# A change to a kernel

A Trainium2 kernel in raw Bass. Each change is traced through the code before it is run; then its result is given, and at the end why.

## The inputs

The reference program's inputs, by name, type and shape:

~~~text
x: float32 [3125, 64]
src: int32 [100000]
dst: int32 [100000]
edge_attr_2: float32 [100000, 2]
L0_gnn_W1: float32 [64, 64]
L0_gnn_a_src1: float32 [64]
L0_gnn_a_dst1: float32 [64]
L0_gnn_b1: float32 [64]
L0_gnn_W2: float32 [64, 64]
L0_gnn_a_src2: float32 [64]
L0_gnn_a_dst2: float32 [64]
L0_gnn_b2: float32 [64]
L1_gnn_W_fc: float32 [64, 64]
L1_gnn_W_attn: float32 [1, 386]
L1_gnn_W_edge: float32 [2, 2]
L1_gnn_W_e2n: float32 [64, 2]
L1_gnn_W_m1: float32 [64, 64]
L1_gnn_W_m2: float32 [64, 64]
L2_gnn_Wk: float32 [2, 64, 64]
L2_gnn_bk: float32 [2, 64]
L2_gnn_Wq: float32 [2, 64, 64]
L2_gnn_bq: float32 [2, 64]
L2_gnn_Wv: float32 [2, 64, 64]
L2_gnn_bv: float32 [2, 64]
L2_gnn_Ws: float32 [2, 64, 64]
L2_gnn_bs: float32 [2, 64]
L2_gnn_bias: float32 [2, 64]
L2_gnn_gamma: float32 [2, 64]
L2_gnn_beta: float32 [2, 64]
L3_gnn_W1: float32 [64, 128]
L3_gnn_b1: float32 [64]
L3_gnn_W2: float32 [64, 64]
L3_gnn_b2: float32 [64]
~~~

## The kernel

This version passes the check below. Parts that the changes do not touch are left out, as marked.

~~~python
import concourse.bass as bass
from concourse import mybir
from contextlib import ExitStack
f32 = mybir.dt.float32
i32 = mybir.dt.int32
u32 = mybir.dt.uint32
bf16 = mybir.dt.bfloat16
ALU = mybir.AluOpType
ACT = mybir.ActivationFunctionType
AX = mybir.AxisListType
P = 128
N, E, D = 3125, 100000, 64
TILES = -(-N // P)
LASTN = N - (TILES - 1) * P
CHUNKS = -(-E // P)
LASTE = E - (CHUNKS - 1) * P
Q = 4
SPANS = -(-CHUNKS // Q)
U = 4
NG = -(-(SPANS + TILES - 1) // U) * U
KEPT = NG // 2
VB = -(-NG * Q // P)
VP = VB * P
REC = 6 * P
NF = 11
F_SRC, F_DREL, F_EREL, F_A0, F_A1, F_M, F_XW, F_SHI, F_W, F_SLO, F_S = range(NF)
WT = D + 1
WA = WT + 3
TW = [WT, WT, WT, 2 * D, 2 * D, D]
BIG = 1e30
LN_EPS = 1e-5
BN_EPS = 1e-5
class At:
    def __init__(self, c, i=None):
        self.c, self.i = c, i
    def times(self, m, a=0):
        return self.c * m + a if self.i is None else self.i * (m * U) + (self.c * m + a)
    def rounds(self, m, a=0):
        return (self.c // U) * m + a if self.i is None else self.i * m + ((self.c // U) * m + a)
    @property
    def slot(self):
        return self.c % U
    def par(self, n):
        return self.c % n
def steps(e, stages, count=NG):
    top = max(lag for lag, _ in stages)
    first = -(-(top + U) // U) * U
    def one(c, i=None):
        for lag, fn in stages:
            if i is not None or 0 <= c - lag < count:
                fn(At(c - lag, i))
    for s in range(first):
        one(s)
    rounds = (count - first) // U
    with e.Fori(0, rounds) as i:
        for k in range(U):
            one(first + k, i)
    for s in range(first + rounds * U, count + top):
        one(s)
def build(nc, A, out):
    ctx = ExitStack()
    with ctx, nc.allow_non_contiguous_dma(reason="small columns and transposed weights"):
        def sb(name, shape, dt=f32):
            return ctx.enter_context(nc.sbuf_tensor(name, shape, dt))
        def pb(name, shape, dt=f32):
            return ctx.enter_context(nc.psum_tensor(name, shape, dt))
        made = {}
        def sem(name):
            if name not in made:
                made[name] = ctx.enter_context(nc.semaphore(name))
            return made[name]
        class Own:
            def __init__(self, e, name):
                self.e, self.sem, self.n = e, sem(name), 0
            def done(self, ins):
                self.n += 1
                ins.then_inc(self.sem, 1)
            def wait(self):
                if self.n:
                    self.e.wait_ge(self.sem, self.n)
            def __call__(self, ins):
                self.done(ins)
                self.wait()
        def gate(e, who, s, val):
            if isinstance(val, int):
                if val > 0:
                    e.wait_ge(s, val)
            else:
                e.wait_ge(s, val)
                e.sem_inc(sem("passed_" + who), 1)
        def hold(e, s, val):
            if not isinstance(val, int) or val > 0:
                e.wait_ge(s, val)
        rec_d = nc.dram_tensor("rec_d", [CHUNKS + 1, REC], i32)
        rows_d = nc.dram_tensor("rows_d", [3, VP * P], bf16)
        tv_d = nc.dram_tensor("tv_d", [VB, P], i32)
        kept_d = nc.dram_tensor("kept_d", [KEPT, P, Q * WT], f32)
        tabs = [nc.dram_tensor(f"tab{k}_d", [TILES * P, w], f32) for k, w in enumerate(TW)]
        X = sb("X", [P, TILES, D])
        X1 = sb("X1", [P, TILES, D])
        TB = sb("TB", [P, TILES, 128])
        KF = sb("KF", [P, TILES, D])
        KS = sb("KS", [P, TILES, 3, D], bf16)
        ROOT = sb("ROOT", [P, TILES, D])
        ACC = sb("ACC", [P, TILES, WA])
        T1 = sb("T1", [P, TILES, D])
        T2 = sb("T2", [P, TILES, D])
        NV = sb("NV", [P, 8, TILES])
        XT = sb("XT", [D + 1, TILES * P])
        WAUG = [sb(f"WAUG{k}", [D + 1, w]) for k, w in enumerate([WT + 2] * 3 + [4 * D] * 2 + [2 * D])]
        WIN = sb("WIN", [D, 8, D])
        WTT = sb("WTT", [D, 6, D])
        W2T = sb("W2T", [D, D])
        AV = sb("AV", [D, 10])
        WE = sb("WE", [2, 2 + 1 + D])
        WES = sb("WES", [P, 2 + 2 * D])
        BIASR = sb("BIASR", [D + 1, 2, D])
        ROW = sb("ROW", [P, 7, D])
        UV = sb("UV", [P, 4, D])
        MU = sb("MU", [P, 2, D])
        MK = sb("MK", [P, 4, D])
        MK2 = sb("MK2", [P, 4, D])
        MK3 = sb("MK3", [P, 4, D])
        CONST = sb("CONST", [P, 1])
        BN = sb("BN", [P, 4, D])
        ident = sb("ident", [P, P])
        ones = sb("ones", [P, P])
        lastones = sb("lastones", [P, P])
        iotab = sb("iotab", [P, P], bf16)
        iotaf = sb("iotaf", [P, P])
        iopf = sb("iopf", [P, 1])
        FLD = sb("FLD", [P, NF, VP])
        TVR = sb("TVR", [1, VP], i32)
        AS = sb("AS", [P, TILES])
        ATB = sb("ATB", [P, 3, TILES], bf16)
        zeros = sb("zeros", [P, P])
        RSTV = sb("RSTV", [P, VB, P])
        ENDV = sb("ENDV", [P, VB, P])
        PM = sb("PM", [P, VB, P])
        SMK = sb("SMK", [P, VB, P])
        HASR = sb("HASR", [1, VP])
        HASE = sb("HASE", [1, VP])
        CINS = sb("CINS", [P, 2, VB])
        CNT = sb("CNT", [P, 2, TILES])
        prep = ExitStack()
        def tmp(name, shape, dt=f32):
            return prep.enter_context(nc.sbuf_tensor(name, shape, dt))
        ioi = tmp("ioi", [P, P], i32)
        iop = tmp("iop", [P, 1], i32)
        flat = lambda T: T[:, :, :].rearrange("p t d -> p (t d)")
        DST_I = flat(ROOT)[0:125, 0:E // 125].bitcast(i32)
        DST_F = flat(T1)[0:125, 0:E // 125]
        DST_J = flat(T2)[0:125, 0:E // 125]
        START = tmp("START", [P, 32])
        VT_F = tmp("VT_F", [P, 32])
        VT_I = tmp("VT_I", [P, 32], i32)
        VIO_I = tmp("VIO_I", [P, VB], i32)
        VIO = tmp("VIO", [P, VB])
        CMP = tmp("CMP", [P, VB, TILES - 1])
        TVP = tmp("TVP", [P, VB])
        TVPI = tmp("TVPI", [P, VB], i32)
        CVF = tmp("CVF", [P, VB])
        CVI = tmp("CVI", [P, VB], u32)
        RB = tmp("RB", [P, 3, VB, P], bf16)
        PADR = tmp("PADR", [1, REC + 1], i32)
        REC_S = flat(FLD)[:, 0:VB * REC].bitcast(i32).rearrange("p (v r) -> p v r", r=REC)
        VF = tmp("VF", [P, NF - 1, VB, P])
        prep.close()
        IDX = sb("IDX", [P, U, Q], u32)
        G = sb("G", [P, U, Q, 128])
        ROWB = sb("ROWB", [P, U, 2 * Q * P], bf16)
        OT = sb("OT", [P, 2, 2 * Q * P], bf16)
        OHC = sb("OHC", [P, 4, Q * P], bf16)
        OHN = OHC[:, 0:2, :].rearrange("p a (q i) -> p a q i", q=Q)
        RSTB = OHC[0:D, :, :]
        HIS = sb("HIS", [P, Q, TILES], bf16)
        THOT = sb("THOT", [P, 2, Q, TILES], bf16)
        PRD = sb("PRD", [P, Q, TILES])
        OEF = sb("OEF", [P, 2, Q * P])
        SO = sb("SO", [D, 2, Q * P])
        PR = sb("PR", [P, 2, Q, D])
        SG = sb("SG", [P, 2, Q, D])
        MSG = sb("MSG", [P, 2, Q, D])
        XS = MSG
        HT = sb("HT", [D, 2, Q * P])
        B = [pb(f"bank{k}", [P, 512]) for k in range(8)]
        block = ctx.enter_context(nc.Block())
        AP_ATT = ["L0a", "L0b", "L1"]
        x_t = A["x"]
        def tiled(ap):
            return ap.rearrange("(t p) w -> p t w", p=P)
        KINDS = ["A", "A", "A", "B", "B", "C"]
        NA_BEFORE = [0, 1, 2, 3, 3, 3]
        ROUNDS = NG // U
        def grp(n, g, per=1, a=0):
            return g.times(per, n * NG * per + per + a * per)
        def ring(n, g, per):
            return g.rounds(per, n * ROUNDS * per + per)
        GATP = [None, None, None, 0, 1, None]
        PREP = [None, None, None, 0, 1, 2]
        def rows_free(n, g, a):
            return {"A": ("picked", grp(n, g, a=a)), "B": ("msg_ready", grp(GATP[n] or 0, g, a=a)),
                    "C": ("pre_ready", grp(2, g, a=a))}[KINDS[n]]
        def direct(n, g):
            return KINDS[n] != "A" or g.c % 2 == 0
        def rows_in(n, g):
            if not direct(n, g):
                return f"kept_in{g.slot}", ring(n, g, 16)
            return f"rows_in{g.slot}", ring(n - 3 * (g.c % 2), g, 64)
        def idx_ready(n, g):
            return f"idx_ready{g.slot}", ring(n - 3 * (g.c % 2), g, 1)
        FILLS = [-(-(KEPT - s) // U) for s in range(U)]
        def ahead(n, g, per, a=0):
            return g.rounds(per, n * FILLS[g.slot] * per + per + a * per)
        def kept_all(e, n):
            for s in range(U):
                e.wait_ge(sem(f"kept_out{s}"), 16 * (n + 1) * FILLS[s])
        def pool_pass(e, n):
            w = TW[n]
            e.wait_ge(sem("table_written"), 16 * (n + 1))
            def fetch(g, done):
                for q in range(Q):
                    e.indirect_dma_start(
                        out=G[:, g.slot, q, 0:w], out_offset=None, in_=tabs[n][:, :],
                        in_offset=bass.IndirectOffsetOnAxis(ap=IDX[:, g.slot, q:q + 1], axis=0),
                    ).then_inc(sem(done), 16)
            def fetch_ahead(g):
                gate(e, "pool", sem("ahead_idx_ready"), g.times(1, n * KEPT + 1))
                gate(e, "pool", sem(f"kept_out{g.slot}"), ahead(n, g, 16, a=-1))
                fetch(g, f"ahead_in{g.slot}")
            def gather(g):
                if direct(n, g):
                    ready, val = idx_ready(n, g)
                    gate(e, "pool", sem(ready), val)
                    fetch(g, f"rows_in{g.slot}")
            if KINDS[n] == "A":
                steps(e, [(0, fetch_ahead)], KEPT)
                kept_all(e, n)
            steps(e, [(0, gather)])
        def act_ahead(e, n):
            def indices(g):
                gate(e, "act", sem(f"ahead_in{g.slot}"), ahead(n, g, 64, a=-1))
                e.activation(IDX[:, g.slot, :], FLD[:, F_SRC, bass.ds(g.times(2 * Q, Q), Q)], ACT.Copy)\
                    .then_inc(sem("ahead_idx_ready"), 1)
            def keep(g):
                gate(e, "act", sem(f"ahead_in{g.slot}"), ahead(n, g, 64))
                e.dma_start(kept_d[bass.ds(g.times(1), 1), :, :].rearrange("o p (q w) -> p (o q) w", q=Q),
                            G[:, g.slot, :, 0:WT]).then_inc(sem(f"kept_out{g.slot}"), 16)
            steps(e, [(3, keep), (0, indices)], KEPT)
            for s in range(U):
                e.wait_ge(sem(f"ahead_in{s}"), 64 * (n + 1) * FILLS[s])
        def sp_kept(e, n):
            kept_all(e, n)
            def load(g):
                if not direct(n, g):
                    gate(e, "sp", sem("picked"), grp(n, g, a=-U))
                    e.dma_start(G[:, g.slot, :, 0:WT],
                                kept_d[bass.ds(half(g), 1), :, :].rearrange("o p (q w) -> p (o q) w", q=Q))\
                        .then_inc(sem(f"kept_in{g.slot}"), 16)
            steps(e, [(0, load)])
        def sp_stream(e, n):
            w = 2 if KINDS[n] == "A" else 1
            def load(g):
                gate(e, "sp", sem("ohT_ready"), grp(n, g, a=-U))
                at = bass.ds(g.times(Q * P), Q * P)
                e.dma_start(ROWB[:, g.slot, 0:w * Q * P].rearrange("p (r i) -> p r i", r=w),
                            rows_d[0:w, at].unsqueeze(0).to_broadcast([P, w, Q * P])).then_inc(sem(f"row_in{g.slot}"), 16)
                if KINDS[n] == "C":
                    gate(e, "sp", sem("scanned"), grp(0, g, a=-U))
                    e.dma_start(RSTB[:, g.slot, :].unsqueeze(1),
                                rows_d[2:3, at].unsqueeze(0).to_broadcast([D, 1, Q * P])).then_inc(sem(f"reset_in{g.slot}"), 16)
            steps(e, [(0, load)])
        def dve_hot(e, n):
            w = 2 * Q * P if KINDS[n] == "A" else Q * P
            used = ("scores_on_pe", n) if KINDS[n] == "A" else ("spread_on_pe", PREP[n])
            def hot(g):
                gate(e, "dve", sem(used[0]), grp(used[1], g, a=-2))
                hold(e, sem(f"row_in{g.slot}"), ring(n, g, 16))
                e.tensor_scalar(OT[:, g.par(2), 0:w], ROWB[:, g.slot, 0:w], iopf[:, :], None, ALU.is_equal)\
                    .then_inc(sem("ohT_ready"), 1)
            return hot
        def half(g):
            return g.c // 2 if g.i is None else g.i * (U // 2) + g.c // 2
        def tile_of(e, g):
            return e.value_load(TVR[0:1, bass.ds(g.times(Q), 1)], min_val=0, max_val=TILES - 1)
        def pe_scores(e, n):
            e.wait_ge(sem("parts_ready"), n + 1)
            def fn(g):
                bank = B[g.par(2)]
                t = tile_of(e, g)
                gate(e, "pe", sem("ohT_ready"), grp(n, g))
                gate(e, "pe", sem("score_read"), grp(n, g, a=-2))
                for q in range(Q):
                    cand = bank[:, TILES * q:TILES * (q + 1)]
                    for k in range(3):
                        e.matmul(cand, OT[:, g.par(2), (Q + q) * P:(Q + q + 1) * P], ATB[:, k, :], start=(k == 0), stop=False)
                    for k in range(3):
                        mm = e.matmul(cand, OT[:, g.par(2), q * P:(q + 1) * P],
                                      KS[:, bass.ds(t, 1), k, 0:1].rearrange("p a o -> p (a o)").to_broadcast([P, TILES]),
                                      start=False, stop=(k == 2))
                mm.then_inc(sem("scores_on_pe"), 1)
            def count(g):
                gate(e, "pe", sem("counts_hot"), grp(n, g))
                first, last = g.i is None and g.c == 0, g.i is None and g.c == NG - 1
                for q in range(Q):
                    mm = e.matmul(B[2][:, 0:TILES], OHN[:, g.par(2), q, :], THOT[:, g.par(2), q, :],
                                  start=(first and q == 0), stop=(last and q == Q - 1))
                mm.then_inc(sem("counted"), 1)
            steps(e, [(0, fn), (2, count)] if n < 2 else [(0, fn)])
        def dve_scores(e, v, n):
            if n == 1:
                e.wait_ge(sem("tiles_in"), 16)
                v(e.tensor_copy(FLD[:, F_M, :], FLD[:, F_W, :].bitcast(i32)))
            def hot_counts(g):
                place, tile = [(F_SLO, F_SHI), (F_DREL, F_M)][n]
                vs = bass.ds(g.times(Q), Q)
                gate(e, "dve", sem("counted"), grp(n, g, a=-2))
                e.tensor_tensor(OHN[:, g.par(2), :, :], FLD[:, place, vs].unsqueeze(2).to_broadcast([P, Q, P]),
                                iotaf[:, :].unsqueeze(1).to_broadcast([P, Q, P]), ALU.is_equal)
                e.tensor_tensor(THOT[:, g.par(2), :, :], FLD[:, tile, vs].unsqueeze(2).to_broadcast([P, Q, TILES]),
                                iotaf[:, 0:TILES].unsqueeze(1).to_broadcast([P, Q, TILES]), ALU.is_equal)\
                    .then_inc(sem("counts_hot"), 1)
            def own_tile(g):
                vs = bass.ds(g.times(Q), Q)
                e.tensor_tensor(HIS[:, :, :], FLD[:, F_SHI, vs].unsqueeze(2).to_broadcast([P, Q, TILES]),
                                iotaf[:, 0:TILES].unsqueeze(1).to_broadcast([P, Q, TILES]), ALU.is_equal).then_inc(sem("tile_hot"), 1)
                gate(e, "dve", sem("scores_on_pe"), grp(n, g))
                hold(e, sem("tile_hot"), grp(n, g))
                e.tensor_tensor(PRD[:, :, :], B[g.par(2)][:, 0:TILES * Q].rearrange("p (q t) -> p q t", q=Q),
                                HIS[:, :, :], ALU.mult).then_inc(sem("score_read"), 1)
                hold(e, sem("score_read"), grp(n, g))
                e.tensor_reduce(FLD[:, F_S, vs], PRD[:, :, :], AX.X, ALU.add)
            steps(e, [(0, dve_hot(e, n)), (1, own_tile), (1, hot_counts)] if n < 2 else [(0, dve_hot(e, n)), (1, own_tile)])
            if n < 2:
                e.wait_ge(sem("counted"), (n + 1) * NG)
# ... lines 336 to 338 left out
        SV = ROOT[:, :, :].rearrange("p t d -> p (t d)")[:, 0:VP].rearrange("p (k i) -> p k i", k=VB)
        FV = T1[:, :, :].rearrange("p t d -> p (t d)")[:, 0:VP].rearrange("p (k i) -> p k i", k=VB)
        MV = T2[:, :, :].rearrange("p t d -> p (t d)")[:, 0:VP].rearrange("p (k i) -> p k i", k=VB)
        LASTR = XT[0:1, 0:VP]
        CARRY = XT[0:1, VP:2 * VP + 1]
        HALVES = [(0, 4), (4, VB)]
        def turn_blocks(e, src, b0, name):
            for h, (k0, k1) in enumerate(HALVES):
                for k in range(k0, k1):
                    mm = e.transpose(B[b0 + h][:, (k - k0) * P:(k - k0 + 1) * P], src(k), ident[:, :])
            mm.then_inc(sem(name), 1)
        def row_out(e, src, name):
            for h, (k0, k1) in enumerate(HALVES):
                for k in range(k0, k1):
                    mm = e.transpose(B[4 + h][0:1, (k - k0) * P:(k - k0 + 1) * P], src(k), ident[:, :])
            mm.then_inc(sem(name), 1)
        def row_in(e, src, name):
            for k in range(VB):
                mm = e.transpose(B[6][:, k:k + 1], src(k), ident[0:1, 0:1])
            mm.then_inc(sem(name), 1)
        def pe_segments(e, n):
            e.wait_ge(sem("scores_ready"), n + 1)
            turn_blocks(e, lambda k: FLD[:, F_S, k * P:(k + 1) * P], 2, "scores_turned")
            e.wait_ge(sem("prefix_done"), n + 1)
            row_out(e, lambda k: FV[:, k, P - 1:P], "prefix_row")
            e.wait_ge(sem("prefix_carry"), n + 1)
            row_in(e, lambda k: CARRY[:, k * P:(k + 1) * P], "prefix_cols")
            e.wait_ge(sem("suffix_done"), n + 1)
            row_out(e, lambda k: MV[:, k, 0:1], "suffix_row")
            e.wait_ge(sem("suffix_carry"), n + 1)
            row_in(e, lambda k: CARRY[:, 1 + k * P:1 + (k + 1) * P], "suffix_cols")
            e.wait_ge(sem("maxima_done"), n + 1)
            turn_blocks(e, lambda k: MV[:, k, :], 0, "maxima_turned")
            e.wait_ge(sem("weights_done"), n + 1)
            turn_blocks(e, lambda k: SV[:, k, :], 2, "weights_back")
        def act_segments(e, n):
            e.wait_ge(sem("scores_turned"), n + 1)
            for h, (k0, k1) in enumerate(HALVES):
                mm = e.activation(SV[:, k0:k1, :].rearrange("p k i -> p (k i)"), B[2 + h][:, 0:(k1 - k0) * P], ACT.Copy)
            mm.then_inc(sem("scores_in_rows"), 1)
            e.wait_ge(sem("exponents_done"), n + 1)
            e.activation(SV, FV, ACT.Exp).then_inc(sem("weights_done"), 1)
            e.wait_ge(sem("maxima_turned"), n + 1)
            for h, (k0, k1) in enumerate(HALVES):
                e.activation(FLD[:, F_M, k0 * P:k1 * P], B[h][:, 0:(k1 - k0) * P], ACT.Copy)
            e.wait_ge(sem("weights_back"), n + 1)
            for h, (k0, k1) in enumerate(HALVES):
                mm = e.activation(FLD[:, F_W, k0 * P:k1 * P], B[2 + h][:, 0:(k1 - k0) * P], ACT.Copy)
            mm.then_inc(sem("attention_ready"), 1)
        def dve_segments(e, v, n):
            slope = [0.2, 0.2, 0.01][n]
            s = FLD[:, F_S, :]
            v(e.tensor_tensor(s, s, FLD[:, F_XW, :], ALU.add))
            v(e.scalar_tensor_tensor(out=s, in0=s, scalar=slope, in1=s, op0=ALU.mult, op1=ALU.max))
            e.sem_inc(sem("scores_ready"), 1)
# ... lines 394 to 400 left out
            v(e.tensor_copy(LASTR[:, 4 * P:VP], B[5][0:1, 0:VP - 4 * P]))
            e.tensor_tensor_scan(CARRY[:, 1:VP + 1], HASR[:, :], LASTR, -BIG, ALU.add, ALU.max).then_inc(sem("prefix_carry"), 1)
            e.wait_ge(sem("prefix_cols"), n + 1)
            v(e.tensor_copy(CINS[:, 0, :], B[6][:, 0:VB]))
            v(e.tensor_tensor(MV, PM[:, :, :], CINS[:, 0, :].unsqueeze(2).to_broadcast([P, VB, P]), ALU.add))
            v(e.tensor_tensor(FV, MV, FV, ALU.max))
            for k in range(VB):
                sc = e.tensor_tensor_scan(MV[:, k, ::-1], ENDV[:, k, ::-1], FV[:, k, ::-1], -BIG, ALU.add, ALU.max)
            sc.then_inc(sem("suffix_done"), 1)
            e.wait_ge(sem("suffix_row"), n + 1)
            e.memset(CARRY[:, VP:VP + 1], -BIG)
            e.tensor_copy(LASTR[:, 0:4 * P], B[4][0:1, :])
            v(e.tensor_copy(LASTR[:, 4 * P:VP], B[5][0:1, 0:VP - 4 * P]))
            e.tensor_tensor_scan(XT[0:1, 2 * VP - 1:VP - 1:-1], HASE[:, ::-1], XT[0:1, VP - 1::-1], -BIG, ALU.add, ALU.max)\
                .then_inc(sem("suffix_carry"), 1)
            e.wait_ge(sem("suffix_cols"), n + 1)
            v(e.tensor_copy(CINS[:, 1, :], B[6][:, 0:VB]))
            v(e.tensor_tensor(FV, SMK[:, :, :], CINS[:, 1, :].unsqueeze(2).to_broadcast([P, VB, P]), ALU.add))
            v(e.tensor_tensor(MV, MV, FV, ALU.max))
            e.sem_inc(sem("maxima_done"), 1)
            v(e.tensor_tensor(FV, SV, MV, ALU.subtract))
            e.sem_inc(sem("exponents_done"), 1)
            e.wait_ge(sem("attention_ready"), n + 1)
        MLP = [B[1], B[7]]
        def pe_spread(e, n, bank):
            def fn(g):
                t = tile_of(e, g)
                gate(e, "pe", sem("ohT_ready"), grp(n, g))
                gate(e, "pe", sem("pre_ready"), grp(PREP[n], g, a=-1))
                for q in range(Q):
                    for k in range(3):
                        mm = e.matmul(bank[:, q * D:(q + 1) * D], OT[:, g.par(2), q * P:(q + 1) * P],
                                      KS[:, bass.ds(t, 1), k, :].rearrange("p a w -> p (a w)"),
                                      start=(k == 0), stop=(k == 2))
                mm.then_inc(sem("spread_on_pe"), 1)
            return fn
        def pe_pick(e, n, w, src, ready):
            def fn(g):
                gate(e, "pe", sem(ready[0]), grp(ready[1], g))
                gate(e, "pe", sem("ohF_ready"), grp(n, g))
                gate(e, "pe", sem("sums_added"), grp(n, g, a=-2))
                for q in range(Q):
                    mm = e.matmul(B[5 + g.par(2)][:, 0:w], OEF[:, g.par(2), q * P:(q + 1) * P], src(g, q),
                                  start=(q == 0), stop=(q == Q - 1))
                mm.then_inc(sem("picked"), 1)
            return fn
        def pe_pass(e, n):
            kind = KINDS[n]
            if kind == "A":
                steps(e, [(0, pe_pick(e, n, WA, lambda g, q: G[:, g.slot, q, 0:WA], ("rows_whole", n)))])
                return
            e.wait_ge(sem("parts_ready"), n + 1)
            if kind == "B":
                steps(e, [(0, pe_spread(e, n, B[0])),
                          (1, pe_pick(e, n, D, lambda g, q: MSG[:, g.par(2), q, :], ("msg_ready", GATP[n])))])
            else:
                def turn(g):
                    gate(e, "pe", sem("hidden_ready"), grp(0, g))
                    gate(e, "pe", sem("hT_copied"), grp(0, g, a=-2))
                    for q in range(Q):
                        mm = e.transpose(B[2 + g.par(2)][0:D, q * P:(q + 1) * P], SG[:, g.par(2), q, :], ident[:, :])
                    mm.then_inc(sem("hT_on_pe"), 1)
                def mlp(g):
                    gate(e, "pe", sem("hT_copied"), grp(0, g))
                    gate(e, "pe", sem("scanned"), grp(0, g, a=-2))
                    e.matmul(MLP[g.par(2)][0:D, :], W2T[:, :], HT[:, g.par(2), :], start=True, stop=True).then_inc(sem("mlp_on_pe"), 1)
                def back(g):
                    gate(e, "pe", sem("scanned"), grp(0, g))
                    gate(e, "pe", sem("ends_copied"), grp(0, g, a=-1))
                    for q in range(Q):
                        mm = e.transpose(B[4][:, q * D:(q + 1) * D], SO[:, g.par(2), q * P:(q + 1) * P], ident[0:D, 0:D])
                    mm.then_inc(sem("back_on_pe"), 1)
                steps(e, [(3, mlp), (0, pe_spread(e, n, B[0])), (2, turn), (4, back),
                          (5, pe_pick(e, n, D, lambda g, q: XS[:, g.par(2), q, :], ("ends_copied", 0)))])
        def act_indices(e, n):
            def fn(g):
                if direct(n, g):
                    free, val = rows_free(n, g, -U)
                    gate(e, "act", sem(free), val)
                    e.activation(IDX[:, g.slot, :], FLD[:, F_SRC, bass.ds(g.times(Q), Q)], ACT.Copy)\
                        .then_inc(sem(idx_ready(n, g)[0]), 1)
            return fn
        def act_pass(e, n):
            kind = KINDS[n]
            if kind == "A":
                def join(g):
                    ready, val = rows_in(n, g)
                    gate(e, "act", sem(ready), val)
                    e.activation(G[:, g.slot, :, WT:WA],
                                 FLD[:, F_A0:F_M + 1, bass.ds(g.times(Q), Q)].rearrange("p f v -> p v f"), ACT.Copy)\
                        .then_inc(sem("rows_whole"), 1)
                steps(e, [(3, join), (0, act_indices(e, n))])
            elif kind == "B":
                def gates(g):
                    gate(e, "act", sem("pre_ready"), grp(PREP[n], g))
                    gate(e, "act", sem("msg_ready"), grp(GATP[n], g, a=-2))
                    e.activation(SG[:, g.par(2), :, :], PR[:, g.par(2), :, :], ACT.Sigmoid).then_inc(sem("gate_ready"), 1)
                steps(e, [(0, act_indices(e, n)), (3, gates)])
            else:
                def hidden(g):
                    gate(e, "act", sem("pre_ready"), grp(2, g))
                    gate(e, "act", sem("hT_on_pe"), grp(0, g, a=-2))
                    e.activation(SG[:, g.par(2), :, :], PR[:, g.par(2), :, :], ACT.Relu).then_inc(sem("hidden_ready"), 1)
                def hT(g):
                    gate(e, "act", sem("hT_on_pe"), grp(0, g))
                    gate(e, "act", sem("mlp_on_pe"), grp(0, g, a=-2))
                    e.activation(HT[:, g.par(2), :], B[2 + g.par(2)][0:D, :], ACT.Copy).then_inc(sem("hT_copied"), 1)
                def ends(g):
                    gate(e, "act", sem("back_on_pe"), grp(0, g))
                    gate(e, "act", sem("picked"), grp(n, g, a=-2))
                    e.activation(XS[:, g.par(2), :, :], B[4][:, 0:Q * D].rearrange("p (a w) -> p a w", a=Q), ACT.Copy)\
                        .then_inc(sem("ends_copied"), 1)
                steps(e, [(0, act_indices(e, n)), (4, hidden), (5, hT), (7, ends)])
        def dve_add(e, n, w):
            def fn(g):
                t = tile_of(e, g)
                gate(e, "dve", sem("picked"), grp(n, g))
                hold(e, sem("sums_added"), grp(n, g, a=-1))
                e.tensor_tensor(ACC[:, bass.ds(t, 1), 0:w], ACC[:, bass.ds(t, 1), 0:w],
                                B[5 + g.par(2)][:, 0:w].unsqueeze(1), ALU.add).then_inc(sem("sums_added"), 1)
            return fn
        def one_hots(e, g, field, weight=None):
            for q in range(Q):
                vq = bass.ds(g.times(Q, q), 1)
                oh = e.tensor_scalar(OEF[:, g.par(2), q * P:(q + 1) * P], iotab[:, :], FLD[:, field, vq],
                                     None if weight is None else FLD[:, weight, vq], ALU.is_equal,
                                     *([] if weight is None else [ALU.mult]))
            oh.then_inc(sem("ohF_ready"), 1)
        def dve_pass(e, n):
            kind = KINDS[n]
            if kind == "A":
                def weigh(g):
                    gate(e, "dve", sem("picked"), grp(n, g, a=-2))
                    one_hots(e, g, F_DREL, F_W)
                steps(e, [(0, weigh), (1, dve_add(e, n, WA))])
                return
            def pre(g):
                ready, val = rows_in(n, g)
                gate(e, "dve", sem(ready), val)
                if kind == "B":
                    gate(e, "dve", sem("gate_ready"), grp(GATP[n], g, a=-2))
                else:
                    gate(e, "dve", sem("hidden_ready"), grp(0, g, a=-2))
                hold(e, sem("spread_on_pe"), grp(PREP[n], g))
                e.tensor_tensor(PR[:, g.par(2), :, :], B[0][:, 0:Q * D].rearrange("p (q d) -> p q d", q=Q),
                                G[:, g.slot, :, 0:D], ALU.add).then_inc(sem("pre_ready"), 1)
            if kind == "B":
                def msg(g):
                    gate(e, "dve", sem("picked"), grp(n, g, a=-2))
                    one_hots(e, g, F_DREL)
                    hold(e, sem("gate_ready"), grp(GATP[n], g))
                    e.tensor_tensor(MSG[:, g.par(2), :, :], SG[:, g.par(2), :, :], G[:, g.slot, :, D:2 * D],
                                    ALU.mult).then_inc(sem("msg_ready"), 1)
                steps(e, [(0, dve_hot(e, n)), (2, msg), (1, pre), (3, dve_add(e, n, D))])
            else:
                def scan(g):
                    p, o = g.par(2), 1 - g.par(2)
                    gate(e, "dve", sem("picked"), grp(n, g, a=-2))
                    one_hots(e, g, F_EREL)
                    gate(e, "dve", sem(f"reset_in{g.slot}"), ring(0, g, 16))
                    gate(e, "dve", sem("mlp_on_pe"), grp(0, g))
                    gate(e, "dve", sem("back_on_pe"), grp(0, g, a=-2))
                    if g.i is None and g.c == 0:
                        init = -BIG
                    else:
                        init = SO[:, o, Q * P - 1:Q * P]
                        hold(e, sem("scanned"), grp(0, g, a=-1))
                    e.tensor_tensor_scan(SO[:, p, :], RSTB[:, g.slot, :], MLP[g.par(2)][0:D, :], init, ALU.add, ALU.max)\
                        .then_inc(sem("scanned"), 1)
                steps(e, [(0, dve_hot(e, n)), (4, scan), (1, pre), (6, dve_add(e, n, D))])
        FULL = CHUNKS - 1
        def sp_prep(e):
            dst = A["dst"]
            x_in = sem("x_in")
            e.dma_start(DST_I, dst.rearrange("(p i) -> p i", p=125)).then_inc(sem("dst_in"), 16)
            e.wait_ge(sem("cleared"), 1)
            e.dma_start(X[:, 0:TILES - 1, :], x_t[0:(TILES - 1) * P, :].rearrange("(t p) w -> p t w", p=P)).then_inc(x_in, 16)
            e.dma_start(X[0:LASTN, TILES - 1, :], x_t[(TILES - 1) * P:N, :]).then_inc(x_in, 16)
            w_in = sem("weights_in")
            n = [0]
            def load(o, i):
                e.dma_start(o, i).then_inc(w_in, 16)
                n[0] += 16
            for c, nm in enumerate(["L0_gnn_W1", "L0_gnn_W2", "L1_gnn_W_fc", "L1_gnn_W_m1", "L1_gnn_W_m2"]):
                load(WIN[:, c, :], A[nm])
            load(WIN[:, 5:7, :].rearrange("o c d -> o (c d)"), A["L3_gnn_W1"])
            load(WIN[:, 7, :], A["L3_gnn_W2"])
            for c, nm in enumerate(["L0_gnn_a_src1", "L0_gnn_a_dst1", "L0_gnn_a_src2", "L0_gnn_a_dst2"]):
                load(AV[:, c:c + 1], A[nm].unsqueeze(1))
            wat = A["L1_gnn_W_attn"]
            for c in range(6):
                load(AV[:, 4 + c:5 + c], wat[0:1, c * D:(c + 1) * D].rearrange("a o -> o a"))
            load(WE[:, 0:2], A["L1_gnn_W_edge"])
            load(WE[:, 2:3], wat[0:1, 6 * D:6 * D + 2].rearrange("a o -> o a"))
            load(WE[:, 3:3 + D], A["L1_gnn_W_e2n"].rearrange("o j -> j o"))
            for l in range(2):
                for c, nm in enumerate("qvks"):
                    load(WAUG[3 + l][0:D, c * D:(c + 1) * D], A["L2_gnn_W" + nm][l, :, :])
                    load(WAUG[3 + l][D:D + 1, c * D:(c + 1) * D], A["L2_gnn_b" + nm][l:l + 1, :])
                load(BIASR[D:D + 1, l, :], A["L2_gnn_bias"][l:l + 1, :])
            load(WAUG[5][D:D + 1, D:2 * D], A["L3_gnn_b1"].unsqueeze(0))
            for c, ap in enumerate([A["L0_gnn_b1"].unsqueeze(0), A["L0_gnn_b2"].unsqueeze(0), A["L2_gnn_gamma"][0:1, :],
                                    A["L2_gnn_gamma"][1:2, :], A["L2_gnn_beta"][0:1, :], A["L2_gnn_beta"][1:2, :],
                                    A["L3_gnn_b2"].unsqueeze(0)]):
                load(ROW[:, c, :], ap.to_broadcast([P, D]))
            assert n[0] == 16 * WEIGHT_LOADS, n[0] // 16
        WEIGHT_LOADS = 5 + 2 + 4 + 6 + 3 + 2 * 9 + 1 + 7
# ... lines 608 to 611 left out
            def put(o, i):
                e.dma_start(o, i).then_inc(done, 16)
                n[0] += 16
# ... lines 615 to 642 left out
        RECORD_PUTS = 20
# ... lines 644 to 656 left out
        def dve_prep(e, v):
# ... lines 658 to 660 left out
            e.memset(zeros[:, :], 0.0)
            e.memset(FLD[:, F_XW, :], 0.0)
            e.memset(FLD[:, F_S, :], 0.0)
            for k in range(3):
                e.memset(WAUG[k][:, D:WT], 0.0)
# ... lines 666 to 672 left out
            e.wait_ge(sem("iota_done"), 1)
            e.tensor_copy(iotab[:, :], ioi[:, :])
            e.tensor_copy(iotaf[:, :], ioi[:, :])
            e.tensor_copy(VIO[:, :], VIO_I[:, :])
            v(e.tensor_copy(iopf[:, :], iop[:, :]))
            v(e.tensor_scalar(ident[:, :], iotaf[:, :], iopf[:, :], None, ALU.is_equal))
            v(e.tensor_scalar(lastones[:, :], ones[:, :], iopf[:, :], float(LASTN), ALU.mult, ALU.mult))
            v(e.tensor_scalar(lastones[:, :], lastones[:, :], float(LASTN * LASTN), None, ALU.is_lt))
# ... lines 681 to 701 left out
            e.wait_ge(sem("records_in"), 16 * VB)
            f = lambda k: VF[:, k, :, :]
            rec = lambda k: REC_S[:, :, k * P:(k + 1) * P]
            tv = TVP[:, :].unsqueeze(2).to_broadcast([P, VB, P])
            HII = REC_S[:, :, 2 * P:3 * P]
            e.tensor_copy(f(F_SRC), rec(0))
            e.tensor_copy(f(F_DREL), rec(1))
            e.tensor_copy(f(F_M), rec(2))
            e.tensor_copy(f(F_EREL), rec(3))
            e.tensor_copy(f(F_A0), REC_S[:, :, 4 * P:6 * P].bitcast(f32).rearrange("p v (k a) -> p v k a", a=2)[:, :, :, 0])
            v(e.tensor_copy(f(F_A1), REC_S[:, :, 4 * P:6 * P].bitcast(f32).rearrange("p v (k a) -> p v k a", a=2)[:, :, :, 1]))
            e.tensor_tensor(f(F_M), f(F_DREL), f(F_M), ALU.not_equal)
            e.tensor_tensor(f(F_EREL), f(F_DREL), f(F_EREL), ALU.is_equal)
            v(e.tensor_scalar(HII, f(F_SRC), -(P / 2 - 0.5), 1.0 / P, ALU.add, ALU.mult))
            v(e.tensor_copy(f(F_SHI), HII))
# ... lines 717 to 719 left out
            v(e.tensor_tensor(f(F_DREL), f(F_DREL), f(F_W), ALU.add))
            e.tensor_scalar(ENDV[:, :, :], f(F_EREL), 0.0, -BIG, ALU.is_equal, ALU.mult)
            v(e.scalar_tensor_tensor(out=f(F_EREL), in0=f(F_EREL), scalar=20000.0, in1=f(F_DREL), op0=ALU.mult, op1=ALU.add))
            e.tensor_scalar(RSTV[:, :, :], f(F_M), -BIG, None, ALU.mult)
# ... lines 724 to 737 left out
            for fl in FIELDS:
                for b0 in range(0, VB, 4):
                    e.wait_ge(sem("fields_on_pe"), r + 1)
                    w = min(4, VB - b0) * P
                    e.tensor_copy(FLD[:, fl, b0 * P:b0 * P + w], B[r % 2][:, 0:w]).then_inc(sem("fields_copied"), 1)
                    r += 1
            for k, row in enumerate([HASR, HASE]):
# ... lines 745 to 764 left out
        FIELDS = [F_SRC, F_DREL, F_EREL, F_A0, F_A1, F_SHI, F_SLO]
# ... lines 766 to 797 left out
        WIDE = [WT + 2] * 3 + [4 * D] * 2 + [2 * D]
        PER = [512 // w for w in WIDE]
        PROJ = [-(-TILES // k) for k in PER]
        PBASE = [sum(PROJ[:k]) for k in range(7)]
        TURNS = -(-TILES // 4)
        XIN = [X, X1, X, X, X1, X]
# ... lines 804 to 822 left out
        def act_project(e, n):
            for k in range(TURNS):
                e.wait_ge(sem("xT_on_pe"), n * TURNS + k + 1)
                w = (min(4 * k + 4, TILES) - 4 * k) * P
                e.activation(XT[0:D, k * 4 * P:k * 4 * P + w], B[k % 2][0:D, 0:w], ACT.Copy).then_inc(sem("xT_copied"), 1)
        def dve_project(e, v, n):
            for k in range(PROJ[n]):
# ... lines 830 to 832 left out
                if KINDS[n] == "A":
                    e.tensor_copy(TB[:, t0:t1, 0:WT], bank[:, :, 0:WT])
                    e.tensor_copy(AS[:, t0:t1], bank[:, :, WT])
                    e.tensor_copy(KF[:, t0:t1, 0:1], bank[:, :, WT + 1:WT + 2]).then_inc(sem("proj_copied"), 1)
                elif KINDS[n] == "B":
                    e.tensor_copy(TB[:, t0:t1, :], bank[:, :, 0:2 * D])
                    e.tensor_copy(KF[:, t0:t1, :], bank[:, :, 2 * D:3 * D])
                    e.tensor_copy(ROOT[:, t0:t1, :], bank[:, :, 3 * D:4 * D]).then_inc(sem("proj_copied"), 1)
                else:
                    e.tensor_copy(TB[:, t0:t1, 0:D], bank[:, :, 0:D])
                    e.tensor_copy(KF[:, t0:t1, :], bank[:, :, D:2 * D]).then_inc(sem("proj_copied"), 1)
            e.wait_ge(sem("proj_copied"), PBASE[n + 1])
            if n == 2:
# ... lines 846 to 862 left out
            if n == 2:
                e.tensor_scalar(FLD[:, F_XW, :], FLD[:, F_A0, :], WES[:, 0:1], None, ALU.mult).then_inc(sem("edge_term"), 1)
                e.wait_ge(sem("edge_term"), 1)
                e.scalar_tensor_tensor(out=FLD[:, F_XW, :], in0=FLD[:, F_A1, :], scalar=WES[:, 1:2], in1=FLD[:, F_XW, :],
# ... lines 867 to 869 left out
        def sp_table(e, n):
            w = TW[n]
            e.wait_ge(sem("proj_copied"), PBASE[n + 1])
            e.dma_start(tiled(tabs[n][:, :]), TB[:, :, 0:w]).then_inc(sem("table_written"), 16)
            e.wait_ge(sem("table_written"), 16 * (n + 1))
        def sums_pe(e, src, bank, o, masked):
            for t in range(TILES):
                lhs = lastones if masked and t == TILES - 1 else ones
                mm = e.matmul(bank[:, o:o + D], lhs[:, :], src[:, t, :], start=(t == 0), stop=(t == TILES - 1))
            mm.then_inc(sem("summed"), 1)
        def per_node(ap):
            return ap.unsqueeze(2).to_broadcast([P, TILES, D])
        def per_feat(ap):
            return ap.unsqueeze(1).to_broadcast([P, TILES, D])
        Z = TB[:, :, 0:D]
        def pe_moments(e):
            for s in range(2):
                e.wait_ge(sem("weighted_z"), s + 1)
                sums_pe(e, T1, B[4], s * D, False)
            for s in range(2):
                e.wait_ge(sem("powers_z"), s + 1)
                sums_pe(e, T2, B[5], (2 * s) * D, False)
                sums_pe(e, T1, B[5], (2 * s + 1) * D, False)
# ... lines 893 to 921 left out
        def act_moments(e):
            e.wait_ge(sem("moments_in"), 1)
            a = MK2[:, :, :].rearrange("p (s k) d -> p s k d", k=2)
            e.activation(a[:, :, 0, :], a[:, :, 0, :], ACT.Sqrt)
            e.activation(a[:, :, 1, :], a[:, :, 1, :], ACT.Ln).then_inc(sem("log_done"), 1)
            e.wait_ge(sem("log_done"), 1)
            e.activation(a[:, :, 1, :], a[:, :, 1, :], ACT.Exp, scale=1.0 / 3).then_inc(sem("roots_done"), 1)
        def layernorm(e, v, last_n):
            v(e.tensor_tensor(T1[:, :, :], T1[:, :, :], X[:, :, :], ALU.add))
            v(e.tensor_reduce(NV[:, 0, :], T1[:, :, :], AX.X, ALU.add))
            v(e.tensor_scalar(NV[:, 0, :], NV[:, 0, :], 1.0 / D, None, ALU.mult))
            v(e.tensor_tensor(T1[:, :, :], T1[:, :, :], per_node(NV[:, 0, :]), ALU.subtract))
            v(e.tensor_tensor(T2[:, :, :], T1[:, :, :], T1[:, :, :], ALU.mult))
            v(e.tensor_reduce(NV[:, 1, :], T2[:, :, :], AX.X, ALU.add))
            v(e.tensor_scalar(NV[:, 1, :], NV[:, 1, :], 1.0 / D, LN_EPS, ALU.mult, ALU.add))
            e.sem_inc(sem("ln_var"), 1)
            e.wait_ge(sem("ln_root"), last_n + 1)
            v(e.reciprocal(NV[:, 3, :], NV[:, 2, :]))
            v(e.tensor_tensor(X[:, :, :], T1[:, :, :], per_node(NV[:, 3, :]), ALU.mult))
        def act_layernorm(e, k):
            e.wait_ge(sem("ln_var"), k + 1)
            e.activation(NV[:, 2, :], NV[:, 1, :], ACT.Sqrt).then_inc(sem("ln_root"), 1)
        def dve_finish(e, v, n):
            e.wait_ge(sem("sums_added"), (n + 1) * NG)
            nv = lambda k: NV[:, k, :]
            if n < 2:
# ... lines 948 to 1011 left out
        def pe_finish(e, n):
            if n in (3, 4):
                e.wait_ge(sem("bn_in"), n - 2)
                sums_pe(e, T1, B[4], 0, True)
                e.wait_ge(sem("bn_sq"), n - 2)
                sums_pe(e, T2, B[5], 0, True)
        def act_finish(e, n):
            if n < 2:
                e.wait_ge(sem("self_in"), n + 1)
                e.activation(NV[:, 6, :], NV[:, 4, :], ACT.Exp)
                e.activation(NV[:, 7, :], NV[:, 5, :], ACT.Exp).then_inc(sem("self_out"), 1)
            if n in (3, 4):
                e.wait_ge(sem("bn_var"), n - 2)
                e.activation(BN[:, 2, :], BN[:, 1, :], ACT.Sqrt).then_inc(sem("bn_root"), 1)
            if n in (1, 2, 4, 5):
                act_layernorm(e, {1: 0, 2: 1, 4: 2, 5: 3}[n])
        @block.gpsimd
        def _(e):
            pool_prep(e)
            for n in range(6):
                pool_pass(e, n)
# ... lines 1033 to 1052 left out
        def _(e):
            pe_prep(e)
            e.wait_ge(sem("walk_in"), 16)
            for n in range(6):
                pe_project(e, n)
                if n == 2:
                    pe_moments(e)
                if KINDS[n] == "A":
                    pe_scores(e, n)
                    pe_segments(e, n)
                pe_pass(e, n)
                pe_finish(e, n)
        @block.scalar
        def _(e):
            act_prep(e)
            for n in range(6):
                act_project(e, n)
                if n == 2:
                    act_moments(e)
                if KINDS[n] == "A":
                    act_ahead(e, n)
                    act_segments(e, n)
                act_pass(e, n)
                act_finish(e, n)
# ... lines 1077 to 1090 left out
_INS = ["x", "src", "dst", "edge_attr_2", "L0_gnn_W1", "L0_gnn_a_src1", "L0_gnn_a_dst1", "L0_gnn_b1", "L0_gnn_W2",
# ... lines 1092 to 1095 left out
def kernel(**inputs):
# ... lines 1097 to 1102 left out
    for name in _INS:
        a = _np.ascontiguousarray(inputs[name])
        arrays[f"in_{name}"] = a
        args[name] = nc.dram_tensor(f"in_{name}", a.shape, _mybir.dt.from_np(a.dtype), kind="ExternalInput").ap()
    result = nc.dram_tensor("out_0", (N, D), _mybir.dt.float32, kind="ExternalOutput").ap()
# ... lines 1108 to 1111 left out
~~~

## The check

Each version is built for the chip and then run in the instruction-level simulator with its race detector on. The run must end, and the outputs must be finite and agree with the reference within bounds. A version can fail by a data race, a semaphore race, a deadlock, NaN or inf, wrong values, a read of memory that it has not written, or a refusal by the build. The simulator fills memory that was never written with NaN and refuses most reads of bytes that still belong to an earlier tile. The race detector takes semaphore waits and drains, with what follows from them, as order. Queue order serves between TensorE's matmuls and transposes, except in the row-tile case below; on another engine it does not order a compute instruction's write after an earlier compute instruction's read, whatever the distance. It also counts as data races, when nothing orders them, two engines on one PSUM bank and 32-partition quadrant, reads included; two matmuls from different row tiles of one tiling mode into one bank and quadrant; and two Pool instructions in which different Q7 cores both read or both write the same 16 partitions, the cores being counted from each operand's start partition. A wait on an engine's compute instruction covers its earlier compute instructions. Most reads of SBUF or PSUM bytes last written under another tensor's name are refused, padding included.

## Change 1, to the kernel above

~~~diff
--- before.py
+++ after.py
@@ -177,11 +177,12 @@
         THOT = sb("THOT", [P, 2, Q, TILES], bf16)
         PRD = sb("PRD", [P, Q, TILES])
         OEF = sb("OEF", [P, 2, Q * P])
+        OEB = OEF[:, :, :].rearrange("p a w -> p (a w)")[:, 0:Q * P].bitcast(bf16).rearrange("p (a w) -> p a w", a=2)
         SO = sb("SO", [D, 2, Q * P])
         PR = sb("PR", [P, 2, Q, D])
         SG = sb("SG", [P, 2, Q, D])
         MSG = sb("MSG", [P, 2, Q, D])
-        XS = MSG
+        XR = MSG[:, 0, :, :].rearrange("p q d -> p (q d)")
         HT = sb("HT", [D, 2, Q * P])
         B = [pb(f"bank{k}", [P, 512]) for k in range(8)]
         block = ctx.enter_context(nc.Block())
@@ -422,14 +423,18 @@
             e.sem_inc(sem("exponents_done"), 1)
             e.wait_ge(sem("attention_ready"), n + 1)
         MLP = [B[1], B[7]]
+        def XP(p, k):
+            o = Q * P + (k % 2) * Q * D
+            return ROWB[:, p + 2 * (k // 2), o:o + Q * D]
         def pe_spread(e, n, bank):
             def fn(g):
                 t = tile_of(e, g)
                 gate(e, "pe", sem("ohT_ready"), grp(n, g))
-                gate(e, "pe", sem("pre_ready"), grp(PREP[n], g, a=-1))
+                gate(e, "pe", sem("pre_ready"), grp(PREP[n], g, a=-2))
+                o = g.par(2) * Q * D
                 for q in range(Q):
                     for k in range(3):
-                        mm = e.matmul(bank[:, q * D:(q + 1) * D], OT[:, g.par(2), q * P:(q + 1) * P],
+                        mm = e.matmul(bank[:, o + q * D:o + (q + 1) * D], OT[:, g.par(2), q * P:(q + 1) * P],
                                       KS[:, bass.ds(t, 1), k, :].rearrange("p a w -> p (a w)"),
                                       start=(k == 0), stop=(k == 2))
                 mm.then_inc(sem("spread_on_pe"), 1)
@@ -466,12 +471,21 @@
                     e.matmul(MLP[g.par(2)][0:D, :], W2T[:, :], HT[:, g.par(2), :], start=True, stop=True).then_inc(sem("mlp_on_pe"), 1)
                 def back(g):
                     gate(e, "pe", sem("scanned"), grp(0, g))
-                    gate(e, "pe", sem("ends_copied"), grp(0, g, a=-1))
+                    gate(e, "pe", sem("ends_split"), grp(0, g, a=-2))
+                    o = g.par(2) * Q * D
                     for q in range(Q):
-                        mm = e.transpose(B[4][:, q * D:(q + 1) * D], SO[:, g.par(2), q * P:(q + 1) * P], ident[0:D, 0:D])
+                        mm = e.transpose(B[4][:, o + q * D:o + (q + 1) * D], SO[:, g.par(2), q * P:(q + 1) * P], ident[0:D, 0:D])
                     mm.then_inc(sem("back_on_pe"), 1)
-                steps(e, [(3, mlp), (0, pe_spread(e, n, B[0])), (2, turn), (4, back),
-                          (5, pe_pick(e, n, D, lambda g, q: XS[:, g.par(2), q, :], ("ends_copied", 0)))])
+                def pick(g):
+                    gate(e, "pe", sem("ends_split"), grp(0, g))
+                    gate(e, "pe", sem("sums_added"), grp(n, g, a=-2))
+                    for q in range(Q):
+                        for k in range(3):
+                            mm = e.matmul(B[5 + g.par(2)][:, 0:D], OEB[:, g.par(2), q * P:(q + 1) * P],
+                                          XP(g.par(2), k)[:, q * D:(q + 1) * D],
+                                          start=(q == 0 and k == 0), stop=(q == Q - 1 and k == 2))
+                    mm.then_inc(sem("picked"), 1)
+                steps(e, [(3, mlp), (0, pe_spread(e, n, B[0])), (2, turn), (5, back), (7, pick)])
         def act_indices(e, n):
             def fn(g):
                 if direct(n, g):
@@ -508,9 +522,9 @@
                 def ends(g):
                     gate(e, "act", sem("back_on_pe"), grp(0, g))
                     gate(e, "act", sem("picked"), grp(n, g, a=-2))
-                    e.activation(XS[:, g.par(2), :, :], B[4][:, 0:Q * D].rearrange("p (a w) -> p a w", a=Q), ACT.Copy)\
-                        .then_inc(sem("ends_copied"), 1)
-                steps(e, [(0, act_indices(e, n)), (4, hidden), (5, hT), (7, ends)])
+                    o = g.par(2) * Q * D
+                    e.activation(XP(g.par(2), 0), B[4][:, o:o + Q * D], ACT.Copy).then_inc(sem("ends_copied"), 1)
+                steps(e, [(0, act_indices(e, n)), (4, hidden), (5, hT), (8, ends)])
         def dve_add(e, n, w):
             def fn(g):
                 t = tile_of(e, g)
@@ -519,10 +533,10 @@
                 e.tensor_tensor(ACC[:, bass.ds(t, 1), 0:w], ACC[:, bass.ds(t, 1), 0:w],
                                 B[5 + g.par(2)][:, 0:w].unsqueeze(1), ALU.add).then_inc(sem("sums_added"), 1)
             return fn
-        def one_hots(e, g, field, weight=None):
+        def one_hots(e, g, field, weight=None, out=OEF):
             for q in range(Q):
                 vq = bass.ds(g.times(Q, q), 1)
-                oh = e.tensor_scalar(OEF[:, g.par(2), q * P:(q + 1) * P], iotab[:, :], FLD[:, field, vq],
+                oh = e.tensor_scalar(out[:, g.par(2), q * P:(q + 1) * P], iotab[:, :], FLD[:, field, vq],
                                      None if weight is None else FLD[:, weight, vq], ALU.is_equal,
                                      *([] if weight is None else [ALU.mult]))
             oh.then_inc(sem("ohF_ready"), 1)
@@ -542,7 +556,8 @@
                 else:
                     gate(e, "dve", sem("hidden_ready"), grp(0, g, a=-2))
                 hold(e, sem("spread_on_pe"), grp(PREP[n], g))
-                e.tensor_tensor(PR[:, g.par(2), :, :], B[0][:, 0:Q * D].rearrange("p (q d) -> p q d", q=Q),
+                o = g.par(2) * Q * D
+                e.tensor_tensor(PR[:, g.par(2), :, :], B[0][:, o:o + Q * D].rearrange("p (q d) -> p q d", q=Q),
                                 G[:, g.slot, :, 0:D], ALU.add).then_inc(sem("pre_ready"), 1)
             if kind == "B":
                 def msg(g):
@@ -555,8 +570,6 @@
             else:
                 def scan(g):
                     p, o = g.par(2), 1 - g.par(2)
-                    gate(e, "dve", sem("picked"), grp(n, g, a=-2))
-                    one_hots(e, g, F_EREL)
                     gate(e, "dve", sem(f"reset_in{g.slot}"), ring(0, g, 16))
                     gate(e, "dve", sem("mlp_on_pe"), grp(0, g))
                     gate(e, "dve", sem("back_on_pe"), grp(0, g, a=-2))
@@ -567,7 +580,17 @@
                         hold(e, sem("scanned"), grp(0, g, a=-1))
                     e.tensor_tensor_scan(SO[:, p, :], RSTB[:, g.slot, :], MLP[g.par(2)][0:D, :], init, ALU.add, ALU.max)\
                         .then_inc(sem("scanned"), 1)
-                steps(e, [(0, dve_hot(e, n)), (4, scan), (1, pre), (6, dve_add(e, n, D))])
+                def split(g):
+                    p, o = g.par(2), g.par(2) * Q * D
+                    gate(e, "dve", sem("picked"), grp(n, g, a=-2))
+                    one_hots(e, g, F_EREL, out=OEB)
+                    hold(e, sem("ends_copied"), grp(0, g))
+                    e.tensor_tensor(XR, B[4][:, o:o + Q * D], XP(p, 0), ALU.subtract).then_inc(sem("rest_made"), 1)
+                    gate(e, "dve", sem("rest_made"), grp(0, g))
+                    e.tensor_copy(XP(p, 1), XR).then_inc(sem("second_made"), 1)
+                    hold(e, sem("second_made"), grp(0, g))
+                    e.tensor_tensor(XP(p, 2), XR, XP(p, 1), ALU.subtract).then_inc(sem("ends_split"), 1)
+                steps(e, [(0, dve_hot(e, n)), (4, scan), (1, pre), (6, split), (8, dve_add(e, n, D))])
         FULL = CHUNKS - 1
         def sp_prep(e):
             dst = A["dst"]
~~~

### Trace

1. Hunks in order.
- New view OEB: the first 512 f32 columns of OEF, seen as bf16 [P, 2, 512]. XS is dropped; XR views MSG slot 0, 256 f32.
- XP(p, k): bf16 pieces in ROWB[:, p or p+2, 512:1024].
- pe_spread: B[0] split into two halves by parity; the pre_ready gate goes from a=-1 to a=-2. Kinds B and C both use it.
- back: B[4] halves by parity, gate on ends_split a=-2, lag 5. pick: three matmuls per q from OEB and XP, lag 7.
- ends: reads a half of B[4], writes XP(p,0), lag 8.
- one_hots gets `out`.
- pre reads the parity half of B[0].
- scan loses the picked gate and the one-hots; split is new at lag 6; dve_add moves to lag 8.

2. Sizes. CHUNKS = 782, SPANS = 196, TILES = 25, so NG = 220. Q*D = 256, so the B[0] halves are columns 0:256 and 256:512. Both lie in one 2 KiB bank and on all 128 partitions.

3. Are the XP bytes free in pass 5? Kind C sets w = 1, so sp_stream loads only ROWB[:, slot, 0:512], and `hot` reads only 0:512. XP(p,0) and XP(p,1) lie at 512:768 and 768:1024 of slot p; XP(p,2) is at 512:768 of slot p+2. They are disjoint from the loads, under the same tensor name, and each is written before pick reads it through ends_split. This closes.

4. Does OEB overwrite what pass 4 still reads? OEB lies in OEF[:, 0, 0:512]. The last pick of pass 4 is g = 219, parity 1, reading OEF[:, 1]. Pick 218 is covered by picked >= 5*220+1-2 = 1099 for split g=0. No overlap is left unordered.

5. Are the new operands legal? The split subtract takes one PSUM input, B[4], and one SBUF input, XP(p,0), with XR in SBUF. Pick has bf16 on both sides and fp32 in PSUM. ends writes bf16 to SBUF. All are legal, and XR, a view of MSG, is written before it is read.

6. Can pass 5 lock up? PE step s needs DVE up to step s, and ACT up to s+2 (turn(s-2) needs hidden(s-2), mlp(s-3) needs hT(s-3)). DVE step u needs PE u-1 and, through split(u-6), ends(u-6) at ACT step u+2. ACT step u+2 needs PE u-1 (hT(u-3), back(u-6)) and DVE u-1 (pre(u-2)). PE u-1 in turn needs DVE u-1 and ACT u+1. Every turn of the chain goes back a step, so no cycle appears.

7. Is B[0] still kept to one engine at a time? Take pass 3, the first to use pe_spread.
- PE step s issues spread(s), then pick(s-1).
- DVE step s issues hot(s), msg(s-2), pre(s-1), add(s-3).
For g=0, spread needs ohT_ready(0). pre(0) is in DVE step 1 and reads B[0][:, 0:256] once spread_on_pe reaches 1.
For g=1, spread needs ohT_ready(1), from hot(1) at the start of DVE step 1, ahead of pre(0). Its gate on pre_ready has value 0*220 + 1 + 1 - 2 = 0, so no wait is issued. It writes B[0][:, 256:512].
PE step 0 has no pick, so nothing stands between spread(0) and spread(1) on that side. Nothing from pre(0) reaches spread(1), and pre(0) does not wait for spread(1). DVE reads and TensorE writes the same bank and the same four quadrants without order.

8. Could pick close it in the middle of the pass? For spread(101), the previous PE step ended with pick(99), which waits for msg_ready(99). That is msg(99) in DVE step 101, which stands before pre(100) in the same step. The gate pre_ready(99) is DVE step 100. ohT_ready(101) is also ahead of pre(100). The last trip, spread(219) against pre(218), has the same order: pick(217) needs msg(217) of DVE step 219, before pre(218). So the pair is open throughout the pass. The old a=-1 gate was what ordered it. The Trainium skill's PSUM page states that a different address in the same bank and quadrant still collides, so separate halves do not help.

9. B[4] in pass 5. back(g+1) needs scanned(g+1) and ends_split(g-1). ends(g) on ACT and the subtract of split(g) on DVE read the other half of B[4]. scan(g+1) is in DVE step g+5, before split(g) in step g+6, so back(g+1) is free to write while either reads. The two readers are ordered with each other by ends_copied, yet neither is ordered with back(g+1). This is the same fault, later.

10. XR has one buffer. The third operation of split(g-1) reads XR; the first of split(g) writes it. Does a DVE wait in between cover that read? scan(g+2) waits for scanned(g+1), which is issued before split(g-1). The picked gate reaches g-2. ends_copied(g) comes from back(g), whose gate covers ends_split(g-2). hot and pre wait on spreads that need only hot(g+5) or earlier. add(g-3) follows split(g-1), but its completion is awaited only by add(g-2), after split(g). No printed wait covers the read, and the check does not take DVE queue order for a write after a read, so a second open pair stands here.

11. Weighing. The XP placement, OEB overlay, operand rules and lags hold. The B[0] pair in pass 3 comes first, needs no unusual schedule to be unordered, and is a PSUM bank conflict between TensorE and VectorE. The B[4] and XR pairs come later and are also data races. The left-out parts of dve_finish and the projection stand outside these loops and cannot order their trips. The forecast is that the race detector stops this version.

Verdict before the run: it fails with a data race (chance of passing: 3 in 100).

### Result

The version failed with a data race.

~~~text
PsumBankConflict: PSUM bank conflict (core 0): PE WRITE(bank0) and the earlier DVE READ(bank0) both use PSUM bank 0, partitions 0-31, and nothing orders them: the earlier instruction is DVE instruction #7264 and engine PE is only synchronized with DVE instructions through #7263.
Prior Instruction I-11884 : DVE TensorTensor wait:S[spread_on_pe]>=1 out=[dt.float32@PR_set:[[512, 128], [1, 256]]] in=[dt.float32@bank0_set:[[512, 128], [1, 256]], dt.float32@G_set:[[2048, 128], [128, 4], [1, 64]]] op=AluOpType.add  update:S[pre_ready]++1
Current Instruction I-4722 :  PE Matmult out=[dt.float32@bank0_set+256:[[512, 128], [1, 64]]] in=[dt.bfloat16@KS_set:R[PE_tmp_4720][[4800, 128], [1, 64]], dt.bfloat16@OT_set+1024:[[2048, 128], [1, 128]]] start_tensor_calc=True stop_tensor_calc=False tile_size=(128, 128) tile_position=(0, 0) 
~~~

## Trying a fix

Step 7 found it: `pre(0)` reads `bank0`, while `spread(1)` writes `bank0_set+256` unordered. `pe_spread` must wait for the preceding `pre` (a=-1), since pass 5 leaves no spare bank. Steps 9 and 10 need ends_split a=-1 in `back` and an `XR` buffer per parity.

~~~diff
--- before.py
+++ after.py
@@ -183,5 +183,5 @@
         SG = sb("SG", [P, 2, Q, D])
         MSG = sb("MSG", [P, 2, Q, D])
-        XR = MSG[:, 0, :, :].rearrange("p q d -> p (q d)")
+        XR = MSG[:, :, :, :].rearrange("p a q d -> p a (q d)")
         HT = sb("HT", [D, 2, Q * P])
         B = [pb(f"bank{k}", [P, 512]) for k in range(8)]
@@ -431,5 +431,5 @@
                 t = tile_of(e, g)
                 gate(e, "pe", sem("ohT_ready"), grp(n, g))
-                gate(e, "pe", sem("pre_ready"), grp(PREP[n], g, a=-2))
+                gate(e, "pe", sem("pre_ready"), grp(PREP[n], g, a=-1))
                 o = g.par(2) * Q * D
                 for q in range(Q):
@@ -472,5 +472,5 @@
                 def back(g):
                     gate(e, "pe", sem("scanned"), grp(0, g))
-                    gate(e, "pe", sem("ends_split"), grp(0, g, a=-2))
+                    gate(e, "pe", sem("ends_split"), grp(0, g, a=-1))
                     o = g.par(2) * Q * D
                     for q in range(Q):
@@ -586,9 +586,9 @@
                     one_hots(e, g, F_EREL, out=OEB)
                     hold(e, sem("ends_copied"), grp(0, g))
-                    e.tensor_tensor(XR, B[4][:, o:o + Q * D], XP(p, 0), ALU.subtract).then_inc(sem("rest_made"), 1)
+                    e.tensor_tensor(XR[:, p, :], B[4][:, o:o + Q * D], XP(p, 0), ALU.subtract).then_inc(sem("rest_made"), 1)
                     gate(e, "dve", sem("rest_made"), grp(0, g))
-                    e.tensor_copy(XP(p, 1), XR).then_inc(sem("second_made"), 1)
+                    e.tensor_copy(XP(p, 1), XR[:, p, :]).then_inc(sem("second_made"), 1)
                     hold(e, sem("second_made"), grp(0, g))
-                    e.tensor_tensor(XP(p, 2), XR, XP(p, 1), ALU.subtract).then_inc(sem("ends_split"), 1)
+                    e.tensor_tensor(XP(p, 2), XR[:, p, :], XP(p, 1), ALU.subtract).then_inc(sem("ends_split"), 1)
                 steps(e, [(0, dve_hot(e, n)), (4, scan), (1, pre), (6, split), (8, dve_add(e, n, D))])
         FULL = CHUNKS - 1
~~~

Each spread now follows the previous `pre`, and each `back` follows both readers of B[4]. `picked` a=-2 covers the last read of the same `XR` parity. The tighter gates could deadlock, but `back(g)` in PE step g+5 needs `split(g-1)` in DVE step g+5, whose needs reach only PE step g+4 and ACT step g+7; ACT then needs turn(g+2). No cycle appears. A fault in pass 5 that the early stop hid is the remaining risk. Chance of passing: 87 in 100.

The patched version passed the check.

The run confirms that the version with all three repairs together passes; it was not run on a chip. The patch cures the fault, but the halves of B[0] and B[4] now overlap nothing. "an `XR` buffer per parity" is not needed here: `ends_split` at `a=-1` reaches `split(g)` through `back(g)` and `ends_copied`. With two `XR` buffers, `back` could wait for `rest_made` at `a=-1` instead. No run tested a hunk alone.

## Why change 1 failed

The deciding rule is in the check: one PSUM bank and 32-partition quadrant used by two engines must be ordered, whatever the columns. Before the change, `a=-1` on `pre_ready` in `pe_spread` and on `ends_copied` in `back` gave that order.

A chip is exposed too. The Trainium skill's PSUM page reports that TensorE writes overlapping VectorE reads in one bank and quadrant, disjoint columns included, raised `PSUM_COLLISION` and mostly gave readers wrong data. This kernel on a chip: not run.

The trace in hindsight. The forecast was right. Steps 7 and 8 decided it, and both hold. One clause is too strong: step 10 says that the completion of `add(g-3)` is awaited only by `add(g-2)`, but `pick(g-1)` on TensorE also waits for it, through `sums_added` at `a=-2`. No DVE wait before `split(g)` rests on that pick, so the step's conclusion stands. Recounted: NG = 220, the 1099 of step 4, and the step 8 orders at spans 101 and 219.

Step 9 omitted one pair: `ends(g+1)` on ACT may read bank 4 beside the subtract of `split(g)`.

The failing run settles the B[0] doubt only. The faults of steps 9 and 10 follow from the code, but that run stopped earlier and did not show them. The patched version has neither: `back` waits for `ends_split` with `a=-1`, which also closes the omitted pair, and `XR` has two buffers, whose reuse the `picked` gate at `a=-2` covers.

To carry over. When a change double-buffers a PSUM result inside one bank and loosens the gate on its reader, check whether TensorE can write one half while VectorE or ScalarE reads the other, and whether VectorE and ScalarE can read the two halves at once; the unit to guard is bank and quadrant, not columns.
